# A change to a kernel

A Trainium2 kernel in raw Bass. Each change is traced through the code before it is run; then its result is given, and at the end why.

## The inputs

From the reference program:

~~~python
kernel_name = 'mk_gnn_resnorm_d4_gnn_r16_5ad15f'
~~~

The reference program's inputs, by name, type and shape:

~~~text
x: float32 [3125, 128]
src: int32 [103125]
dst: int32 [103125]
edge_weight: float32 [103125]
L0_gnn_Wq: float32 [128, 128]
L0_gnn_bq: float32 [128]
L0_gnn_Wk: float32 [128, 128]
L0_gnn_bk: float32 [128]
L0_gnn_Wv: float32 [128, 128]
L0_gnn_bv: float32 [128]
L0_gnn_Wo: float32 [128, 128]
L0_gnn_bo: float32 [128]
L0_gnn_ln1_g: float32 [128]
L0_gnn_ln1_b: float32 [128]
L0_gnn_W1: float32 [128, 512]
L0_gnn_b1: float32 [512]
L0_gnn_W2: float32 [512, 128]
L0_gnn_b2: float32 [128]
L0_gnn_ln2_g: float32 [128]
L0_gnn_ln2_b: float32 [128]
L1_gnn_W_self: float32 [2, 128, 128]
L1_gnn_b_self: float32 [2, 128]
L1_gnn_W_neigh: float32 [2, 128, 128]
L1_gnn_b_neigh: float32 [2, 128]
L1_gnn_layer_bias: float32 [2, 128]
L1_gnn_W_agg: float32 [128, 128]
L1_gnn_b_agg: float32 [128]
L2_gnn_W1l: float32 [128, 128]
L2_gnn_b1l: float32 [128]
L2_gnn_W1r: float32 [128, 128]
L2_gnn_b1r: float32 [128]
L2_gnn_a1: float32 [4, 32]
L2_gnn_c1: float32 [128]
L2_gnn_g1: float32 [128]
L2_gnn_be1: float32 [128]
L2_gnn_W2l: float32 [128, 128]
L2_gnn_b2l: float32 [128]
L2_gnn_W2r: float32 [128, 128]
L2_gnn_b2r: float32 [128]
L2_gnn_a2: float32 [4, 32]
L2_gnn_c2: float32 [128]
L2_gnn_g2: float32 [128]
L2_gnn_be2: float32 [128]
L2_gnn_W3l: float32 [128, 128]
L2_gnn_b3l: float32 [128]
L2_gnn_W3r: float32 [128, 128]
L2_gnn_b3r: float32 [128]
L2_gnn_a3: float32 [1, 128]
L2_gnn_c3: float32 [128]
L2_gnn_g3: float32 [128]
L2_gnn_be3: float32 [128]
L3_gnn_W: float32 [128, 128]
L3_gnn_b: float32 [128]
L3_gnn_gamma: float32 [128]
L3_gnn_beta: float32 [128]
~~~

## The kernel

This version passes the check below. Parts that the changes do not touch are left out, as marked.

~~~python
from contextlib import ExitStack
import concourse.bass as bass
import concourse.mybir as mybir
F32 = mybir.dt.float32
I32 = mybir.dt.int32
ALU = mybir.AluOpType
ACT = mybir.ActivationFunctionType
BF16 = mybir.dt.bfloat16
X_AXIS = mybir.AxisListType.X
P = 128
N_NODES = 3125
N_EDGES = 103125
D = 128
BLOCKS = -(-N_NODES // P)
GROUP = 4
# ... lines 16 to 29 left out
RING_STEPS = 32
# ... lines 31 to 72 left out
PORTIONS = STEPS // PORTION
PORTION_GROUPS = PORTION // GROUP
# ... lines 75 to 82 left out
RING_PORTIONS = 3
# ... lines 84 to 88 left out
        self.sem, self.base = sem, 0
    def at(self, n):
        return n + self.base
# ... lines 92 to 114 left out
        self.eng, self.count, self.n = eng, count, 0
# ... lines 116 to 126 left out
class Sweeps:
    def __init__(self, B, *stages, orders={}, beside=None):
        halves = HALVES if len(stages) > 1 else ((0, GROUPS),)
        turns = [(s, h) for s in range(len(stages)) for h in range(len(halves))]
        def order_of(which):
            return [(step, g) for s, h in orders.get(which, turns) for step in stages[s] if step[1] == which for g in range(*halves[h])]
# ... lines 133 to 181 left out
        (name, e, after, emit), g = self.ordered["tensor"][at]
# ... lines 183 to 187 left out
        for at in self.of_group[self.groups[-1]]:
            self.one(eng, at)
class Loads:
    def __init__(self, B, pairs):
        self.pairs, self.landed = pairs, B.count("load_beside")
    def issue(self, eng):
        for dst, src in self.pairs:
            eng.dma_start(dst, src, allow_slow_non_contiguous=True).then_inc(self.landed.sem, 16)
    def wait(self, eng):
        eng.wait_ge(self.landed.sem, self.landed.at(16 * len(self.pairs)))
    def done(self):
        self.landed.advance(16 * len(self.pairs))
# ... lines 200 to 212 left out
def transpose_steps(B, name, src, dst, after):
    def turn(eng, g):
# ... lines 215 to 220 left out
    return [(name + ".turn", "tensor", after, turn), (name, "scalar", [name + ".turn"], keep)]
# ... lines 222 to 235 left out
def add_step(name, dst, a, b, after, op=ALU.add):
# ... lines 237 to 254 left out
def layernorm_steps(B, name, dst, src, after, gamma=None, beta=None):
# ... lines 256 to 266 left out
        return eng.activation(grp(rs, g, GROUP), var, ACT.Sqrt, bias=B.eps[:, 0:1])
# ... lines 268 to 299 left out
def load(B, pairs):
    landed = B.count("load")
    with B.nc.Block() as block:
        @block.sync
        def _(eng):
            for dst, src in pairs:
                eng.dma_start(dst, src, allow_slow_non_contiguous=True).then_inc(landed.sem, 16)
            eng.wait_ge(landed.sem, landed.at(16 * len(pairs)))
    landed.advance(16 * len(pairs))
# ... lines 309 to 319 left out
class EdgeOrder:
    CHECKS = 3
    def __init__(self, B, ctx, tab, dst_f, step_f, ones):
# ... lines 323 to 331 left out
        self.before, self.after = B.sb(ctx, "before", [P, P]), B.sb(ctx, "after", [P, P])
# ... lines 333 to 339 left out
    def compare(self, eng):
# ... lines 341 to 343 left out
        eng.tensor_scalar(self.before[:, :], self.B.iota[:, :], self.step_f[:, 0:1], None, ALU.is_lt)
# ... lines 345 to 358 left out
def sort_edges_if_needed(B, order):
    nc = B.nc
    tab, keys, counters, placed = order.tab, order.keys, order.counters, order.placed
    flag, before, after, edge_p, zero = order.flag, order.before, order.after, order.edge_p, order.zero
    token, wait_holder = B.count("sort_token").sem, B.count("sort_wait_holder").sem
    moved_in = [B.count(f"sort_moved{j}").sem for j in range(5)]
    with ExitStack() as ctx:
# ... lines 366 to 386 left out
        count_steps = [
# ... lines 388 to 395 left out
            tt(part, same, before, ALU.mult), total_of(rank, part),
# ... lines 397 to 422 left out
        def program(which):
            def run(eng):
                unsorted = eng.value_load(flag[0:1, 0:1], min_val=0, max_val=1)
                with eng.If(unsorted):
                    if which == "vector":
                        eng.sem_inc(token, 1)
                    at = 1
                    for moved, (steps, turns) in zip(moved_in, phases):
                        per = sum(n for _, n, _ in steps)
                        moves_per = sum(16 for e, _, _ in steps if e == "gpsimd")
                        def turn(c):
                            done, m = at, 0
                            for e, n, emit in steps:
                                if e == which:
                                    eng.wait_ge(token, c * per + done)
                                if e == which == "gpsimd":
                                    eng.sem_inc(wait_holder, 1)
# ... lines 440 to 442 left out
                                    eng.sem_inc(token, 1)
# ... lines 444 to 446 left out
                        if turns == 1:
                            turn(0)
                        else:
                            with eng.Fori(0, turns) as c:
                                turn(c)
                        at += per * turns
# ... lines 453 to 459 left out
class FirstQueries:
    def __init__(self, B, parts_ctx, ctx):
# ... lines 462 to 468 left out
        before = "xt"
        for dst, c in ((q, "q"), (k_, "k"), (v_, "v")):
            steps.append(matmul_step(c + "mm", B, [(xt, wt["W" + c][:, :])], [before]))
            steps.append(add_row_step(c, dst, B.ps, wt["b" + c], ALU.add, [c + "mm"]))
            before = c
# ... lines 474 to 703 left out
        self.B, self.eng = B, eng
# ... lines 705 to 723 left out
        self.lo, self.at, self.w = (B.sb(ctx, n, [P, A_PAD]) for n in ("adj_lo", "adj_at", "adj_w"))
# ... lines 725 to 754 left out
        at, lo, dst = (B.sb(ctx, n, [P, A_COLS, P]) for n in ("a_at", "a_lo", "a_dst"))
# ... lines 756 to 886 left out
                    out=by_turn[:, :, 0], in0=part_int[:, 0:A_STEPS].rearrange("p (i s) -> p i s", s=A_TURN)[:, :, A_TURN - 1],
                    scalar=float(NEED_FIELD), in1=by_turn[:, :, 0], op0=ALU.mult, op1=ALU.add))
                link(eng.tensor_copy(A.evac_table[:, :], read[:, 0:n]))
                next_block = bounds[0:1, 0:BLOCKS * BLOCK_WINDOWS].rearrange("p (k j) -> p k j", j=BLOCK_WINDOWS)[:, 1:BLOCKS, 0]
                link(eng.tensor_scalar(part_int[:, 0:BLOCKS - 1], next_block, 1.0, None, ALU.add))
                link(eng.tensor_scalar(part_int[:, 0:BLOCKS - 1], part_int[:, 0:BLOCKS - 1], 1, None, ALU.arith_shift_right))
                link(eng.memset(A.end_table[:, :], n))
                link(eng.tensor_copy(A.end_table[:, 0:BLOCKS - 1], part_int[:, 0:BLOCKS - 1]))
                eng.wait_ge(picked[0].sem, picked[0].at(16 * A_COLS))
                eng.tensor_scalar(lo_i[:, :, :], rows["src"][:, :, :], P - 1, None, ALU.bitwise_and)
                link(eng.tensor_scalar(hi_i[:, :, :], rows["src"][:, :, :], 7, None, ALU.arith_shift_right))
                link(eng.tensor_copy(lo[:, :, :], lo_i[:, :, :]))
                assert link.n == turned_at, link.n
                eng.tensor_scalar(at[:, :, :], hi_i[:, :, :], float(WIN), None, ALU.mult)
                eng.wait_ge(picked[1].sem, picked[1].at(16 * A_COLS))
                link(eng.tensor_tensor(dst[:, :, :], rows["dst"][:, :, :], window[:, :].rearrange(
                    "p (c o) -> p c o", o=1).to_broadcast([P, A_COLS, P]), ALU.subtract))
                link(eng.tensor_scalar(dst[:, :, :], dst[:, :, :], -0.5, WIN - 0.5, ALU.max, ALU.min))
                link(eng.tensor_tensor(at[:, :, :], at[:, :, :], dst[:, :, :], ALU.add))
            @block.tensor
            def _(eng):
                eng.wait_ge(ve.sem, ve.at(1))
                for c in range(0, A_COLS, 4):
                    n = min(4, A_COLS - c)
                    ins = eng.matmul(B.ps[:, c * P:(c + n) * P], ones[:, :], diag[:, c:c + n, :], start=True, stop=True)
                ins.then_inc(pe.sem, 1)
                eng.wait_ge(ve.sem, ve.at(turned_at))
                for c in range(A_COLS):
                    ins = eng.transpose(B.ps[:, 2048 + c * P:2048 + (c + 1) * P], lo[:, c, :], B.ident[:, :])
                ins.then_inc(pe.sem, 1)
                eng.wait_ge(ve.sem, ve.at(turned_at + 3))
                for c in range(A_COLS):
                    ins = eng.transpose(B.ps[:, c * P:(c + 1) * P], at[:, c, :], B.ident[:, :])
                ins.then_inc(pe.sem, 1)
                eng.wait_ge(picked[2].sem, picked[2].at(16 * A_COLS))
                eng.wait_ge(act.sem, act.at(1))
                for c in range(A_COLS):
                    ins = eng.transpose(B.ps[:, 2048 + c * P:2048 + (c + 1) * P], rows["w"][:, c, :], B.ident[:, :])
                ins.then_inc(pe.sem, 1)
            @block.scalar
            def _(eng):
                for j, (t, base) in enumerate(((A.lo, 2048), (A.at, 0), (A.w, 2048))):
                    eng.wait_ge(pe.sem, pe.at(j + 2))
                    eng.activation(t[:, :], B.ps[:, base:base + A_PAD], ACT.Copy).then_inc(act.sem, 1)
        ve.advance(turned_at + 3)
        pe.advance(4)
        act.advance(3)
        for c in picked:
            c.advance(16 * A_COLS)
def dot_scores_and_adjacency(B, A, table, heads, query_parts, logits, loads):
    nc = B.nc
    width = 2 * D
    dim = D // heads
    LOCALS = 4
    with ExitStack() as ctx:
        rows = B.sb(ctx, "rows", [P, RING_STEPS * width])
        local = B.sb(ctx, "local_ring", [P, LOCALS, WIDE], BF16)
        off = B.sb(ctx, "off", [P, 2, WIDE], BF16)
        hot_t = B.sb(ctx, "hot_t", [P, 2, WIDE], BF16)
        z = B.sb(ctx, "z", [P, 2, WIDE])
        lo = B.sb(ctx, "lo_hot", [P, A_HOTS, A_GROUP, P])
        at = B.sb(ctx, "at_hot", [P, A_HOTS, A_GROUP, SPAN])
        stage = B.sb(ctx, "stage", [P, BLOCKS * A_LINE])
        landed = [B.count(f"gather{s}") for s in range(RING_STEPS)]
        kept = [B.count(f"kept{q}") for q in range(RING_GROUPS)]
        local_in = [B.count(f"local{q}") for q in range(LOCALS)]
        index, off_made, hot_made, asked, zed = (B.count(n) for n in ("index", "off", "hot", "asked", "zed"))
        hots, weighed, summed, copied, room, stored = (
            B.count("adj_" + n) for n in ("hots", "weighed", "summed", "copied", "room", "stored"))
        wait_holder = B.count("wait_holder")
        def group_rows(q, lo_col):
            return rows[:, q * GROUP * width:(q + 1) * GROUP * width].rearrange(
                "p (k w) -> p k w", w=width)[:, :, lo_col:lo_col + D]
        def steps_of(t, n, k):
            return t[:, bass.ds(n * A_GROUP + k, 2)].rearrange("p (k o) -> p k o", o=1)
        with nc.Block() as block:
            @block.gpsimd
            def _(eng):
                with eng.Fori(0, RING_TURNS) as i:
                    for h in range(RING_GROUPS // 2):
# ... lines 967 to 977 stand in the diff
                eng.sem_inc(room.sem, 2)
                loads.issue(eng)
                end = eng.alloc_register(f"end{B.fresh()}")
                lines = stage[:, :].rearrange("p (h l) -> p h l", l=A_LINE)
                with eng.Fori(0, BLOCKS) as b:
                    eng.load(end, A.end_table[0:1, bass.ds(b, 1)])
                    eng.wait_ge(copied.sem, eng.snap(end, min_val=1, max_val=A_STEPS // 2) + copied.at(A_SLOTS))
                    eng.dma_start(B.adj[bass.ds(b * P, P), :].rearrange("p (h d) -> p h d", d=P),
                                  lines[:, :, bass.ds((b % 2) * P, P)]).then_inc(stored.sem, 16)
                    eng.wait_ge(stored.sem, stored.at(16) + b * 16)
                    eng.sem_inc(room.sem, 1)
                eng.free_register(end)
                for q in range(RING_GROUPS):
                    eng.wait_ge(kept[q].sem, kept[q].at(16 * RING_TURNS))
                loads.wait(eng)
            @block.scalar
            def _(eng):
                def ask(n, q):
                    eng.activation(B.index_ring[:, q * GROUP:(q + 2) * GROUP],
                                   B.edge_src[:, bass.ds(n * GROUP, 2 * GROUP)], ACT.Copy).then_inc(index.sem, 1)
                def make_hot_t(n, slot, ring, landed_at):
                    eng.wait_ge(asked.sem, asked.at(1) + n)
                    eng.wait_ge(local_in[ring].sem, landed_at)
                    eng.activation(off[:, slot, :], local[:, ring, :], ACT.Square, bias=B.part[:, 1:2]).then_inc(off_made.sem, 1)
                    eng.wait_ge(off_made.sem, off_made.at(1) + n)
                    eng.activation(hot_t[:, slot, :], off[:, slot, :], ACT.Relu, bias=B.part[:, 2:3], scale=-1.0
                                   ).then_inc(hot_made.sem, 1)
                def fetch(n, slot):
                    eng.dma_start(local[:, slot, :], bass.AP(tensor=B.local_rows.tensor, offset=n * WIDE,
                                                             ap=[[0, P], [1, WIDE]])).then_inc(local_in[slot].sem, 16)
                def keep(n, q):
                    eng.dma_start(over_groups(B.spool[bass.ds(n * P, P), :]), group_rows(q, D)).then_inc(kept[q].sem, 16)
                pairs = RING_GROUPS // 2
                regs = [[eng.alloc_register(f"evac{B.fresh()}") for j in range(A_TURN // 4)] for h in range(pairs)]
                need = eng.alloc_register(f"need{B.fresh()}")
                for n in range(3):
                    fetch(n, n)
                for q in range(0, AHEAD, 2):
                    ask(q, q)
                make_hot_t(0, 0, 0, local_in[0].at(16))
                with eng.Fori(0, RING_TURNS) as i:
                    for q in range(RING_GROUPS):
                        n = i * RING_GROUPS + q
                        if q % 2 == 0:
                            pair = i * (RING_GROUPS // 2) + q // 2
                            eng.load(regs[q // 2], A.evac_table[0:1, bass.ds(pair * (A_TURN // 2), A_TURN // 2)].bitcast(I32))
                            twos = [eng.snap(r, donate=True, min_val=0, max_val=(1 << 31) - 1) for r in regs[q // 2]]
                            eng.reg_alu(need, twos[0] // NEED_FIELD, 31, ALU.bitwise_and)
                            eng.wait_ge(room.sem, eng.snap(need, min_val=0, max_val=BLOCKS - 1) + (room.at(0) + 1))
                            eng.wait_ge(zed.sem, zed.at((AHEAD + 2) * 2) + n * 2)
                            ask(n + AHEAD, (q + AHEAD) % RING_GROUPS)
                        eng.wait_ge(off_made.sem, off_made.at(1) + n)
                        fetch(n + 3, (q + 3) % LOCALS)
                        ring = (q + 1) % LOCALS
                        make_hot_t(n + 1, (q + 1) % 2, ring, local_in[ring].at(16 * ((q + 1) // LOCALS + 1))
                                   + i * (16 * RING_GROUPS // LOCALS))
                        for k in range(A_PAIRS):
                            j = (q % 2) * A_PAIRS + k
                            eng.wait_ge(summed.sem, summed.at(A_HOTS * A_PAIRS + k + 1) + n * A_PAIRS)
                            eng.wait_ge(copied.sem, copied.at(A_SLOTS + k - 1) + n * A_PAIRS)
                            write = field(twos[j // 2], 16 * (j % 2), READ_FIELD, A_LINE // (2 * WIN) - 1, 2 * WIN)
                            read = field(twos[j // 2], 16 * (j % 2) + READ_FIELD.bit_length() - 1, 8, A_SLOTS - 1, 512) + A_BANK * 512
                            eng.activation(stage[:, :].rearrange("p (h l) -> p h l", l=A_LINE)[:, :, bass.ds(write, 2 * WIN)]
                                           .rearrange("p h (w d) -> p h w d", d=WIN),
                                           B.ps[:, bass.ds(read, 512)].rearrange("p (w r) -> p w r", w=2)[:, :, 0:SPAN]
                                           .rearrange("p w (h d) -> p h w d", d=WIN), ACT.Copy).then_inc(copied.sem, 1)
                        for s in range(q * GROUP, (q + 1) * GROUP):
                            eng.wait_ge(landed[s].sem, landed[s].at(16) + i * 16)
                        keep(n, q)
                for r in sum(regs, []) + [need]:
                    eng.free_register(r)
            @block.vector
            def _(eng):
                eng.sem_inc(zed.sem, RING_GROUPS * 2)
                def make_adjacency_hots(n, slot):
                    eng.wait_ge(summed.sem, summed.at(A_PAIRS) + n * A_PAIRS)
                    for k in range(0, A_GROUP, 2):
                        ins = eng.tensor_tensor(at[:, slot, k:k + 2, :],
                                                A.iota[:, :].rearrange("p (o n) -> p o n", o=1).to_broadcast([P, 2, SPAN]),
                                                steps_of(A.at, n, k).to_broadcast([P, 2, SPAN]), ALU.is_equal)
# ... lines 1058 to 1064 left out
                with eng.Fori(0, RING_TURNS) as i:
                    for q in range(RING_GROUPS):
# ... lines 1067 to 1069 left out
                        for s in range(q * GROUP, (q + 1) * GROUP):
                            eng.wait_ge(landed[s].sem, landed[s].at(16) + i * 16)
# ... lines 1072 to 1078 left out
            def _(eng):
                eng.sem_inc(asked.sem, 2)
                eng.sem_inc(summed.sem, A_HOTS * A_PAIRS)
                eng.sem_inc(copied.sem, A_SLOTS)
# ... lines 1083 to 1121 left out
        for c in landed:
# ... lines 1123 to 1212 left out
class BesideFirstPass:
# ... lines 1214 to 1216 left out
    def __init__(self, B, ctx, gat, turned, biases):
# ... lines 1218 to 1221 left out
        self.ve, self.pe, self.dma, self.stored, self.turn, self.copied, self.summed = (
            B.count("portion_" + n) for n in ("ve", "pe", "dma", "stored", "turn", "copied", "summed"))
# ... lines 1224 to 1238 left out
    def tensor(self, eng, n):
        B = self.B
        if n == self.TURN_AFTER:
            for j in range(4):
                ins = eng.transpose(self.bank(j * D, D), self.turned[j][1], B.ident[:, :])
            ins.then_inc(self.turn.sem, 1)
        if n == self.LAST_TURN_AFTER:
            eng.wait_ge(self.copied.sem, self.copied.at(4))
            eng.transpose(self.bank(0, D), self.turned[4][1], B.ident[:, :]).then_inc(self.turn.sem, 1)
# ... lines 1248 to 1253 left out
    def scalar(self, eng):
# ... lines 1255 to 1259 left out
        for j, (dst, _) in enumerate(self.turned):
            eng.wait_ge(self.turn.sem, self.turn.at(1 + j // 4))
# ... lines 1262 to 1342 left out
    def done(self):
# ... lines 1344 to 1347 left out
        self.turn.advance(2)
        self.copied.advance(5)
        self.summed.advance(4)
        self.loads.done()
def gat_pass(B, table, heads, att, xt, xl, own, w_r, b_r, make_end):
    nc = B.nc
    dim = D // heads
    R = heads * PORTION
    SUM_BANKS, ASK_BANK, TURN_BANK = 4, 4, 6
    HOTS, MIXES = 4, 4
    OPS, TURNED, KEPT, SCORED = 24, 6, 5, 2 * PORTION_GROUPS + 1
    BEHIND = PORTION_GROUPS + PORTION_GROUPS // 2
    ASKED_FOR = STEP_GROUPS + 3
    with ExitStack() as ctx:
        rows = B.sb(ctx, "rows", [P, RING_PORTIONS, PORTION_GROUPS, GROUP * LINE])
        index = B.sb(ctx, "index", [P, RING_PORTIONS, PORTION], I32)
        local = B.sb(ctx, "local_ring", [P, LOCALS, WIDE], BF16)
        hot_t = B.sb(ctx, "hot_t", [P, HOTS, WIDE])
        z = B.sb(ctx, "z", [P, 2, WIDE])
        lg = B.sb(ctx, "logits", [P, RING_PORTIONS, P])
        hot = B.sb(ctx, "vhot", [P, MIXES, WIDE])
        mix = B.sb(ctx, "mix", [P, MIXES, WIDE])
        mask = B.sb(ctx, "mask", [P, RING_PORTIONS, MASK_WIDE])
        row_mask = B.sb(ctx, "row_mask", [1, RING_PORTIONS, ROW_WIDE])
        queries = B.sb(ctx, "xr", [P, GROUPS * WIDE])
        lt, top, ex, total, run = (B.sb(ctx, n, [P, P]) for n in ("lt", "top", "ex", "total", "run"))
        scans = B.sb(ctx, "scans", [P, 2 * P])
        alpha = B.sb(ctx, "alpha", [P, R])
        carry = B.sb(ctx, "carry", [P, 3])
        scale = B.sb(ctx, "scale", [P, heads])
        kept_max = B.sb(ctx, "kept_max", [P, RING_PORTIONS, PORTION, 2, 4])
        row_f, row_b, row_s, open_f, open_b, open_s = (
            B.sb(ctx, n, [1, heads, OPEN]) for n in ("row_f", "row_b", "row_s", "open_f", "open_b", "open_s"))
        carry_row = B.sb(ctx, "carry_row", [1, 3, P])
        sum_before, factor, newest = (B.sb(ctx, n, [1, heads]) for n in ("sum_before", "factor", "newest"))
        ones = B.sb(ctx, "row_ones", [1, P])
        landed = [B.count(f"gather{g}") for g in range(RING_PORTIONS * PORTION_GROUPS)]
        local_in = [B.count(f"local{r}") for r in range(LOCALS)]
        masks_in = [B.count(f"masks{h}") for h in range(RING_PORTIONS)]
        asked_index, hot_made, asked, zed, reduced = (
            B.count("gat_" + n) for n in ("index", "hot", "asked", "zed", "reduced"))
        soft, turned, kept, stored = (B.count("gat_" + n) for n in ("soft", "turned", "kept", "stored"))
        hot_v, mixed, used, moved, blank = (B.count("gat_" + n) for n in ("hot_v", "mixed", "used", "moved", "blank"))
        wait_holder = B.count("wait_holder")
        picked = [B.count(f"gat_picked{half}") for half in range(2)]
        end = make_end(z[:, :, :].rearrange("p s w -> p (s w)"), hot)
        targets, of_nodes = (B.count("gat_" + n) for n in ("targets", "of_nodes"))
        NODE_OPS = 5
        def node_op(g, k):
            return g * NODE_OPS + k
        def run_portions(eng, emit):
            with eng.Fori(0, 1):
                emit(0, 0, 0, True, False)
            with eng.Fori(0, 1):
                emit(1, 1, 0, True, True)
            with eng.Fori(0, PORTIONS // RING_PORTIONS) as i:
                emit(i * RING_PORTIONS + 2, 2, i, True, True)
                emit(i * RING_PORTIONS + 3, 0, i + 1, True, True)
                emit(i * RING_PORTIONS + 4, 1, i + 1, True, True)
            emit(PORTIONS, 2, PORTIONS // RING_PORTIONS, False, True)
            emit(PORTIONS + 1, 0, PORTIONS // RING_PORTIONS + 1, False, False)
        def summed(p, q, ahead):
            if not isinstance(p, int):
                return True
            return 0 <= p * PORTION_GROUPS + q + ahead - BEHIND < STEP_GROUPS
        def turned_in(k):
            return B.bank(TURN_BANK + k % 2)
        def bank_after(four, shift, banks):
            return ((four // (1 << (shift + 2)) + banks) % SUM_BANKS).with_bounds(min_val=0, max_val=SUM_BANKS - 1) * 512
        def in_portion(t, q):
            return t.rearrange("p (h s) -> p s h", h=heads)[:, q * GROUP:(q + 1) * GROUP, :]
        def by_head(row):
            return row.rearrange("p (h s) -> p h s", h=heads)
        def mask_of(slot, at, n):
            return mask[0:R, slot, at:at + n]
        def row_of(slot, at, n):
            return row_mask[:, slot, at:at + n].rearrange("p (o s) -> p o s", o=1).to_broadcast([1, heads, n])
        def scan_row(slot, at):
            return row_mask[:, slot, at:at + heads * OPEN]
        def flat(t):
            return t[:, :, :].rearrange("p h s -> p (h s)")
# ... lines 1429 to 1442 stand in the diff
                        return
# ... lines 1444 to 1455 stand in the diff
                run_portions(eng, portion)
                eng.wait_ge(stored.sem, stored.at(16 * (RING_PORTIONS + PORTIONS)))
                for b in range(BLOCKS):
                    eng.indirect_dma_start(B.got[:, b, :, :].rearrange("p j h -> p (j h)"), None, B.maxima,
                                           bass.IndirectOffsetOnAxis(ap=B.node_at[:, b:b + 1], axis=0)).then_inc(picked[b >= HALVES[1][0] * GROUP].sem, 16)
            @block.sync
            def _(eng):
                eng.sem_inc(stored.sem, 16 * RING_PORTIONS)
                def fetch(n, ring):
                    if not (isinstance(n, int) and n < LOCALS):
                        eng.wait_ge(hot_made.sem, hot_made.at(1 - LOCALS) + n)
                    eng.dma_start(local[:, ring, :], bass.AP(tensor=B.local_rows.tensor, offset=n * WIDE,
                                                             ap=[[0, P], [1, WIDE]])).then_inc(local_in[ring].sem, 16)
                def fetch_masks(p, slot):
                    if not isinstance(p, int):
                        eng.wait_ge(soft.sem, soft.at(-OPS) + p * OPS)
                    for h in range(heads):
                        eng.dma_start(mask[h * PORTION:(h + 1) * PORTION, slot, :],
                                      B.masks[bass.ds(p * PORTION, PORTION), :]).then_inc(masks_in[slot].sem, 16)
                    eng.dma_start(row_mask[:, slot, :], B.row_masks[bass.ds(p, 1), :]).then_inc(masks_in[slot].sem, 16)
                def store_maxima(j, of):
                    eng.wait_ge(kept.sem, kept.at(KEPT) + j * KEPT)
                    eng.dma_start(B.maxima.rearrange("(l s) c -> l s c", s=STEPS)[:, bass.ds(j * PORTION, PORTION), :],
                                  kept_max[:, of, :, :, :].rearrange("p s j h -> p s (j h)")).then_inc(stored.sem, 16)
                def portion(p, slot, turn, scored, weighed):
                    if scored:
                        for q in range(PORTION_GROUPS):
                            fetch(p * PORTION_GROUPS + q, q % LOCALS)
                            if q == 2 and not (isinstance(p, int) and p < 2):
                                store_maxima(p - 2, (slot - 2) % RING_PORTIONS)
                            if q == 4:
                                fetch_masks(p, slot)
                    elif weighed:
                        for n in range(STEP_GROUPS, ASKED_FOR):
                            fetch(n, n % LOCALS)
                        for j in (p - 2, p - 1):
                            store_maxima(j, j % RING_PORTIONS)
                run_portions(eng, portion)
                eng.wait_ge(stored.sem, stored.at(16 * (RING_PORTIONS + PORTIONS)))
                end.sync(eng)
            @block.scalar
            def _(eng):
                def ask(p, slot):
                    eng.activation(index[:, slot, :], B.edge_src[:, bass.ds(p * PORTION, PORTION)], ACT.Copy).then_inc(asked_index.sem, 1)
                def make_hot(v, m):
                    eng.wait_ge(used.sem, used.at(1) + m)
                    for k in range(GROUP):
                        ins = eng.activation(hot[:, v % MIXES, k * P:(k + 1) * P], B.iota[:, :], ACT.Square, scale=-1.0,
                                             bias=B.edge_local[:, bass.ds(m * GROUP + k, 1)])
                    ins.then_inc(hot_v.sem, 1)
                    eng.wait_ge(hot_v.sem, hot_v.at(1) + m * 2)
                    eng.activation(hot[:, v % MIXES, :], hot[:, v % MIXES, :], ACT.Relu, bias=B.part[:, 2:3], scale=-4.0).then_inc(hot_v.sem, 1)
                def move(m, q, regs):
                    four = regs.load(q, 1, m)[0]
                    eng.wait_ge(used.sem, used.at(MIXES + 1) + m)
                    eng.wait_ge(moved.sem, moved.at(2) + m)
                    eng.activation(B.sums[:, bass.ds(field(four, 26, 8, GROUPS - 1, 512), 512)],
                                   B.ps[:, bass.ds(bank_after(four, 24, SUM_BANKS - 1), 512)], ACT.Copy).then_inc(moved.sem, 1)
                def portion(p, slot, turn, scored, weighed):
                    for q in range(PORTION_GROUPS):
                        n = p * PORTION_GROUPS + q
                        if summed(p, q, -1):
                            move(n - 1 - BEHIND, q, moved_blocks[slot])
                        if scored and q == 0:
                            eng.wait_ge(zed.sem, zed.at(1) + n)
                            ask(p + 2, (slot + 2) % RING_PORTIONS)
                        if weighed and q == 0:
                            bank = turned_in(0)
                            eng.wait_ge(turned.sem, turned.at(1 - TURNED) + p * TURNED)
                            eng.activation(lt[0:R, :], bank[0:R, 0:P], ACT.Copy).then_inc(kept.sem, 1)
                        if weighed and q == 3:
                            bank = turned_in(3)
                            eng.wait_ge(turned.sem, turned.at(4 - TURNED) + p * TURNED)
                            eng.wait_ge(mixed.sem, mixed.at(RING_PORTIONS * PORTION_GROUPS - PORTION_GROUPS) + p * PORTION_GROUPS)
                            eng.activation(row_s[:, :, 1:OPEN], by_head(bank[0:1, P:P + R]), ACT.Copy)
                            eng.activation(alpha[:, :], bank[:, 0:R], ACT.Copy).then_inc(kept.sem, 1)
                        if weighed and q == 5:
                            bank = turned_in(5)
                            eng.wait_ge(stored.sem, stored.at(0) + p * 16)
                            eng.wait_ge(turned.sem, turned.at(6 - TURNED) + p * TURNED)
# ... lines 1536 to 1556 left out
            def _(eng):
# ... lines 1558 to 1569 left out
                eng.sem_inc(soft.sem, OPS)
                eng.sem_inc(zed.sem, 1)
                eng.sem_inc(mixed.sem, RING_PORTIONS * PORTION_GROUPS)
# ... lines 1573 to 1575 left out
                def portion(p, slot, turn, scored, weighed):
# ... lines 1577 to 1586 left out
                    def scan_maxima():
                        kept_at(1)
                        eng.wait_ge(masks_in[other].sem, masks_in[other].at(16 * (heads + 1))
                                    + (turn if slot else turn - 1) * (16 * (heads + 1)))
# ... lines 1591 to 1655 left out
                    for q in range(PORTION_GROUPS):
                        n = p * PORTION_GROUPS + q
                        zz = z[:, q % 2, :]
                        if scored:
                            here = landed[slot * PORTION_GROUPS + q]
                            eng.wait_ge(asked.sem, asked.at(3) + n)
                            eng.wait_ge(here.sem, here.at(16 * GROUP) + turn * (16 * GROUP))
# ... lines 1663 to 1719 left out
            def _(eng):
                eng.sem_inc(asked.sem, 2)
                eng.sem_inc(used.sem, MIXES)
                eng.sem_inc(moved.sem, 2)
# ... lines 1724 to 1742 left out
                def portion(p, slot, turn, scored, weighed):
# ... lines 1744 to 1788 left out
                    turns = (turn_logits, turn_ends, turn_carry, turn_weights, turn_sums, turn_totals)
                    clear = (None, None if isinstance(p, int) and p == 1 else lambda: eng.wait_ge(kept.sem, kept.at(-KEPT) + p * KEPT),
# ... lines 1791 to 1799 left out
                    for q in range(PORTION_GROUPS):
# ... lines 1801 to 1803 left out
                        if weighed and q < len(turns):
                            if clear[q]:
                                clear[q]()
                            turns[q]()
# ... lines 1808 to 1823 left out
        for t in range(RING_PORTIONS):
            turns = len(range(t, PORTIONS, RING_PORTIONS))
            masks_in[t].advance(16 * (heads + 1) * turns)
            for q in range(PORTION_GROUPS):
                landed[t * PORTION_GROUPS + q].advance(16 * GROUP * turns)
# ... lines 1829 to 1893 left out
class NextTable:
# ... lines 1895 to 1941 left out
        eng.activation(grp(self.h, g), self.B.bank(g), ACT.Relu, scale=self.wt["g_col"][:, 0:1], bias=self.wt["be_col"][:, 0:1]
                       ).then_inc(self.kept.sem, 1)
# ... lines 1944 to 2048 left out
    def tensor(self, eng):
        B, h = self.B, self.h
        def turn(g):
# ... lines 2052 to 2062 left out
        for g in range(GROUPS):
            turn(g)
# ... lines 2065 to 2227 left out
def value_pass(B, heads, extra, extra_width):
    nc = B.nc
    dim = D // heads
    with ExitStack() as ctx:
# ... lines 2232 to 2245 left out
        with nc.Block() as block:
# ... lines 2247 to 2277 left out
            def _(eng):
                eng.memset(B.extra_sums[:, :, :], 1.0)
                eng.memset(parts[:, :, :, :], 0.0).then_inc(blank.sem, 1)
                eng.sem_inc(mixed.sem, BODY_GROUPS)
# ... lines 2282 to 2294 left out
            def _(eng):
                eng.sem_inc(used.sem, BODY_GROUPS)
# ... lines 2297 to 2345 left out
def attention_layer(B, queries, parts_ctx, allocate):
# ... lines 2347 to 2349 left out
    with ExitStack() as ctx:
# ... lines 2351 to 2396 left out
        before = "ht"
        for c in range(hidden):
            inner += [(f"ff{c}", "tensor", [before], hidden_mm(c)),
                      (f"relu{c}", "scalar", [f"ff{c}"], hidden_relu(c))]
            before = f"relu{c}"
        inner += [matmul_step("ff", B, [(h1[c], w2[:, c, :]) for c in range(hidden)], [before])]
# ... lines 2403 to 2627 left out
~~~

## The check

Each version is built for the chip and then run in the instruction-level simulator with its race detector on. The run must end, and the outputs must be finite and agree with the reference within bounds. A version can fail by a data race, a semaphore race, a deadlock, NaN or inf, wrong values, a read of memory that it has not written, or a refusal by the build. The simulator fills memory that was never written with NaN and refuses most reads of bytes that still belong to an earlier tile.

## Change 1, to the kernel above

~~~diff
--- before.py
+++ after.py
@@ -967,11 +967,12 @@
                         eng.wait_ge(index.sem, index.at(h + 1) + i * (RING_GROUPS // 2))
                         for q in range(2 * h, 2 * h + 2):
                             eng.wait_ge(kept[q].sem, kept[q].at(0) + i * 16)
-                            if q >= 2:
-                                before = landed[(q - 1) * GROUP - 1]
-                                eng.wait_ge(before.sem, before.at(16) + i * 16)
                             eng.sem_inc(wait_holder.sem, 1)
                             for s in range(q * GROUP, (q + 1) * GROUP):
+                                if q and s == q * GROUP + GROUP // 2:
+                                    earlier = landed[q * GROUP - 1]
+                                    eng.wait_ge(earlier.sem, earlier.at(16) + i * 16)
+                                    eng.sem_inc(wait_holder.sem, 1)
                                 gather_rows(B, eng, rows, table, width, s, landed)
             @block.sync
             def _(eng):
@@ -1429,14 +1430,14 @@
         with nc.Block() as block:
             @block.gpsimd
             def _(eng):
-                def wait_landed(p, slot, turn, q, gathers):
+                def wait_landed(p, slot, turn, q):
                     if q >= 0:
                         group, turns = landed[slot * PORTION_GROUPS + q], turn
                     elif isinstance(p, int) and p == 0:
                         return
                     else:
                         group, turns = landed[(slot - 1) % RING_PORTIONS * PORTION_GROUPS + PORTION_GROUPS + q], turn - (slot == 0)
-                    eng.wait_ge(group.sem, group.at(16 * gathers) + turns * (16 * GROUP))
+                    eng.wait_ge(group.sem, group.at(16 * GROUP) + turns * (16 * GROUP))
                     eng.sem_inc(wait_holder.sem, 1)
                 def portion(p, slot, turn, scored, weighed):
                     if not scored:
@@ -1444,12 +1445,11 @@
                     eng.wait_ge(asked_index.sem, asked_index.at(1) + p)
                     for q in range(PORTION_GROUPS):
                         eng.wait_ge(mixed.sem, mixed.at(1 + q) + p * PORTION_GROUPS)
-                        if q < 2 and isinstance(p, int) and p == 0:
-                            eng.sem_inc(wait_holder.sem, 1)
+                        eng.sem_inc(wait_holder.sem, 1)
                         for k in range(GROUP):
                             s = q * GROUP + k
-                            if k == 0:
-                                wait_landed(p, slot, turn, q - 2, GROUP)
+                            if k == GROUP // 2:
+                                wait_landed(p, slot, turn, q - 1)
                             eng.indirect_dma_start(rows[:, slot, q, k * LINE:(k + 1) * LINE], None, table,
                                                    bass.IndirectOffsetOnAxis(ap=index[:, slot, s:s + 1], axis=0)
                                                    ).then_inc(landed[slot * PORTION_GROUPS + q].sem, 16)
~~~

### Trace

1. The diff, hunk by hunk.
   - Hunk 1, `dot_scores_and_adjacency`, gpsimd: drops the wait at the head of groups `q >= 2` on `landed[(q - 1) * GROUP - 1]`. Adds, for `q >= 1` and before the third gather of the group, a wait on `landed[q * GROUP - 1]` plus `sem_inc(wait_holder)`. Touches `rows` and the per-slot `landed` semaphores.
   - Hunk 2, `gat_pass`, `wait_landed`: parameter `gathers` goes and the count becomes `16 * GROUP`.
   - Hunk 3, `gat_pass`, `portion`: `sem_inc(wait_holder)` becomes unconditional per group. The landed wait moves from `k == 0` for group `q - 2` to `k == 2` for group `q - 1`.

2. Hunk 1, values. `RING_STEPS = 32`, `GROUP = 4`, and one semaphore exists for each of 32 slots. With `RING_GROUPS = 8`, group q owns slots 4q to 4q+3.
   - q=0: `q and ...` is false, so no wait.
   - q=1: at s=6, `earlier = landed[3]`, threshold `at(16) + i*16`.
   - q=4: at s=18, `landed[15]`.
   - q=7: at s=30, `landed[27]`.

   Each slot is gathered once per turn. If each gather adds 16 (the body of `gather_rows` is left out), slot 3 holds 16 after turn 0, 32 after turn 1 and 16(i+1) after turn i. The consumer's line `eng.wait_ge(landed[s].sem, landed[s].at(16) + i * 16)` uses the same formula, so the count agrees.

3. Can the new wait block for ever? `landed[q*GROUP-1]` is incremented by a gather issued on this same queue, in group q-1 of the same turn. For q=1 that is s=3, issued before s=6. Its own preconditions (`index`, `kept[q]`) were already met when it was issued. A DMA engine does not wait on semaphores, as the Trainium skill's DMA page says. The gather therefore lands whatever the scalar, vector or tensor queues do, and no cycle forms through this wait.

4. Can another increment meet it? Slot 3 in turn i+1 is issued by gpsimd only after gpsimd has passed the turn-i wait at s=6. The value 16(i+1) needs every one of that DMA's 16 increments, since earlier turns supply only 16i. The DMA page warns about two DMAs in flight sharing one semaphore; here slot 3 has its own. Turn i's gather cannot overlap turn i-1's on that semaphore: `keep` for the group follows scalar waits on all four landed slots, and gpsimd waits `kept[q].at(0) + i * 16`. This is closed by that kept wait.

5. What did the removed wait protect? It held back group q until the last gather of q-2 had landed. Two things could have leaned on it.
   - `rows` overwrite: slots of group q are reused after `kept[q].at(0) + i*16`. The store out of the upper half must have finished, and the vector reads of the lower half need separate cover.
   - `index_ring` overwrite: scalar waits `zed.at((AHEAD + 2) * 2) + n * 2`. The vector pre-increment is 16, so the real count required is 2(n + AHEAD + 2 - 8). That covers groups up to n + AHEAD - 7, exactly the two that `ask(n + AHEAD, ...)` replaces. The vector queue waits on landed slots before it scores a group, so the gathers reading those indices are complete.

   The same `zed` chain leads to `index`, on which gpsimd waits before it issues the gathers of a pair. The vector reads of `rows` are therefore ordered too, provided `zed` follows the reads; that increment is in left-out lines the diff leaves untouched. None of these orders passed through the removed wait.

6. Does the amount in flight grow? Before, groups q-1 and q could be outstanding: 8 gathers. Across the turn boundary, q=0 and q=1 had no landed wait, so groups 6, 7, 0 and 1 gave 16. After, the bound inside a turn is 4 + 2 = 6. At the boundary it is group 7, group 0 and two gathers of group 1, or 10. Only the last gather of a group is waited on, in both versions. Pressure on the descriptor rings falls. Correctness of data rests on the per-slot waits of the consumers.

7. Waits and their holder in hunk 1. The order is now: index wait, kept wait, `sem_inc(wait_holder.sem, 1)`, two gathers, landed wait, `sem_inc(wait_holder.sem, 1)`, two gathers. Every wait is still followed by a holder instruction before a gather. No printed line waits on `wait_holder`, so the extra 7 increments per turn meet no threshold.

8. Hunk 2, call sites. `wait_landed` is a local function whose printed caller is in hunk 3, and that call now passes four arguments to four parameters. The old call passed `GROUP`, so the threshold `group.at(16 * GROUP) + turns * (16 * GROUP)` is the same number, 64 + 64·turns.

9. Hunk 3, indices with `RING_PORTIONS = 3`.
   - p=0, slot 0, q=0: the argument is -1 and the function returns, so there is no wait.
   - p=0, q=1: `landed[0]` ≥ 64. Its four gathers were issued at q=0, so this can be met.
   - p=1, slot 1, turn 0, q=0: index 0·PG + PG - 1, turns 0, threshold 64. This is the last group of p=0, fully issued.
   - p=2, slot 2, i=0, q=0: last group of slot 1, turns 0, threshold 64, filled by p=1.
   - p=3, slot 0, turn 1: (0-1)%3 = 2, turns = 1 - 1 = 0, threshold 64, filled by p=2.
   - Middle, i=5: p=17, slot 2, turn 5 reads slot 1 with turns 5. That slot served p=1, 4, 7, 10, 13 and 16, six rounds or 384, and the threshold is 64 + 320 = 384.
   - p=3i+4, slot 1, turn i+1: slot 0 with turns i+1. It served p=0, 3, ..., 3i+3, i+2 rounds, and the threshold is 64(i+2).
   - Last two portions: `scored` is False and the function returns at once.

10. Shared-semaphore hazard in `gat_pass`: four gathers share one group semaphore. An intermediate value would be ambiguous, but 64(t+1) is the total of all of them. The next round's gathers on that group come a whole ring later on the same queue, after this wait. Moving the wait to `k == 2` of the next group waits for no partial count. The final scored group has no such gpsimd wait, but vector waits `here.at(16 * GROUP) + turn * (16 * GROUP)` for it.

11. Reuse of `rows` and `index` in `gat_pass`. The gate for rows is `mixed.at(1 + q) + p * PORTION_GROUPS`, unchanged and still ahead of the first gather, now followed by its own holder. For `index`, `ask(p + 2, ...)` overwrites the slot of p-1 after `zed.at(1) + p*PG`. With a pre-increment of 1, that means p·PG real increments, if vector adds one per group (left out, untouched). Neither depends on the old `q - 2` wait.

12. Deadlock in `gat_pass`: at `k == 2` gpsimd has issued half of group q and waits for q-1. Those DMAs were all issued earlier and need nobody. Vector may wait for group q meanwhile, but gpsimd resumes on landing alone. This closes on the issue order of the `k` loop.

13. Weighing. The riskiest new access is the cross-portion wait at q=0, `k == 2`, whose slot and turn arithmetic could be one off. The rounds in step 9 match `group.at(16 * GROUP) + turns * (16 * GROUP)` for every slot. Data ordering remains on `kept`, `zed`, `mixed` and the consumers' landed waits. What remains is the larger total of `wait_holder`, more increments with no printed waiter. The forecast is a pass.

Verdict before the run: it passes the check (chance of passing: 91 in 100).

### Result

The version passed the check. It also gave the right result on a Trainium2 chip.

## Why change 1 passed

A near version failed with a semaphore race:

~~~text
SemaphoreRace: Pool (I-8881) waits for semaphore $139 s_gather0 >= 448, which can be met by Pool (I-8862) (incremented it to 432), Pool (I-8865) (incremented it to 448) and also by Pool (I-8868) (incremented it to 464), Pool (I-8871) (incremented it to 480): on hardware the wait may pass after either.
~~~

From that version to this one (the hunks that bear on the fault; one other is left out):

~~~diff
--- before.py
+++ after.py
@@ -1434,5 +1431,5 @@
             @block.gpsimd
             def _(eng):
-                def wait_landed(p, slot, turn, q, gathers):
+                def wait_landed(p, slot, turn, q):
                     if q >= 0:
                         group, turns = landed[slot * PORTION_GROUPS + q], turn
@@ -1441,5 +1438,5 @@
                     else:
                         group, turns = landed[(slot - 1) % RING_PORTIONS * PORTION_GROUPS + PORTION_GROUPS + q], turn - (slot == 0)
-                    eng.wait_ge(group.sem, group.at(16 * gathers) + turns * (16 * GROUP))
+                    eng.wait_ge(group.sem, group.at(16 * GROUP) + turns * (16 * GROUP))
                     eng.sem_inc(wait_holder.sem, 1)
                 def portion(p, slot, turn, scored, weighed):
@@ -1449,12 +1446,9 @@
                     for q in range(PORTION_GROUPS):
                         eng.wait_ge(mixed.sem, mixed.at(1 + q) + p * PORTION_GROUPS)
-                        if q < 2 and isinstance(p, int) and p == 0:
-                            eng.sem_inc(wait_holder.sem, 1)
+                        eng.sem_inc(wait_holder.sem, 1)
                         for k in range(GROUP):
                             s = q * GROUP + k
-                            if k == 0:
-                                wait_landed(p, slot, turn, q - 2, GROUP)
                             if k == GROUP // 2:
-                                wait_landed(p, slot, turn, q - 1, GROUP // 2)
+                                wait_landed(p, slot, turn, q - 1)
                             eng.indirect_dma_start(rows[:, slot, q, k * LINE:(k + 1) * LINE], None, table,
                                                    bass.IndirectOffsetOnAxis(ap=index[:, slot, s:s + 1], axis=0)
~~~

The easiest place to break was the moved wait in `gat_pass`, because the four gathers of a group all increment one semaphore, `landed[slot * PORTION_GROUPS + q].sem`. The line that keeps it right is `eng.wait_ge(group.sem, group.at(16 * GROUP) + turns * (16 * GROUP))`. It asks for the full 64 of the round, and by then all four gathers of that group are issued and none of the next round is. Only one set of increments can meet it.

The near version also called `wait_landed(p, slot, turn, q - 1, GROUP // 2)`, a threshold of 32 into the round while all four gathers could be in flight. Its message names `s_gather0 >= 448`, met by increments to 432 and 448 and also by those to 464 and 480. These are likely the four gathers of group 0 in the first round: 448 - 32 puts the start at 416, and the full count is 480.

The rule is in the message and in the Trainium skill's page on DMA bandwidth and descriptors. A DMA's 16 increments come from engines that finish independently, so a partial sum over several DMAs in flight does not say which have landed. Moving the call to `k == GROUP // 2` with the full count still lets two gathers of the next group be issued first.

The trace in hindsight. The forecast was right. Step 10 decided it: "Moving the wait to `k == 2` of the next group waits for no partial count", with step 9 showing that each threshold equals the rounds issued. Recounted, the 384 for slot 1 before p=17 and the 64(i+2) for slot 0 both hold. Step 13 ranks slot and turn arithmetic as the riskiest point, while the near run failed on the partial count that step 10 covers. Steps 2, 5 and 11 lean on left-out lines: the increment in `gather_rows` and the vector's `zed` increments. The result settles those doubts for the simulator's check, and the reported chip run gave the right result.

To carry over. When a wait on a semaphore shared by several DMAs is moved or its count changed, check that every increment on that semaphore that the threshold does not count is ordered after the wait or after the increments that it counts. A threshold equal to the full sum of every increment issued so far, with no later DMA on it issued before the wait, is one way to have this.
